# A change to a kernel

A Trainium2 kernel in raw Bass. Each change is traced through the code before it is run; then its result is given, and at the end why.

## The inputs

The reference program's inputs, by name, type and shape:

~~~text
x: float32 [4, 512, 512]
ctx_2048: float32 [4, 64, 512]
mask_BxS2_bk0: bool [4, 64]
L0_attn_Wq: float32 [2048, 512]
L0_attn_Wk: float32 [512, 512]
L0_attn_Wv: float32 [512, 512]
L0_attn_Wo: float32 [512, 2048]
L0_ffn_router_weight: float32 [8, 512]
L0_ffn_router_bias: float32 [8]
L0_ffn_gate_up_proj: float32 [8, 512, 1024]
L0_ffn_gate_up_proj_bias: float32 [8, 1024]
L0_ffn_down_proj: float32 [8, 512, 512]
L0_ffn_down_proj_bias: float32 [8, 512]
~~~

## The kernel

This version passes the check below. Parts that the changes do not touch are left out, as marked.

~~~python
from contextlib import ExitStack
import numpy as np
import concourse.bass as bass
from concourse import mybir
F32 = mybir.dt.float32
F32R = mybir.dt.float32r
U32 = mybir.dt.uint32
U8 = mybir.dt.uint8
I32 = mybir.dt.int32
BF16 = mybir.dt.bfloat16
ALU = mybir.AluOpType
ACT = mybir.ActivationFunctionType
AX = mybir.AxisListType
P = 128
B, L, D = 4, 512, 512
T = B * L
TT = T // P
# ... lines 18 to 21 left out
MEM = 64
E, I = 8, 512
# ... lines 24 to 32 left out
TILE = 256
NT = 2 * T // TILE + E - 1
REGIONS = E * T // TILE + NT
NX = NT - E
ROW = D + E
# ... lines 38 to 50 left out
def ln_stats(nc, dve, s, norms):
# ... lines 52 to 57 left out
    for pre, t, src, stats, mv, var_eps in norms:
        k = t % 2
        dve.wait_ge(s[pre + "aggr_done"], t + 1)
        nc.vector.tensor_scalar(var_eps[:, k, 0:1], mv[:, k, 1:2], EPS, None, ALU.add).then_inc(s[pre + "eps_done"], 1)
        nc.vector.tensor_scalar(var_eps[:, k, 1:2], mv[:, k, 0:1], -1.0, None, ALU.mult).then_inc(s[pre + "eps_done"], 1)
def ln_norm(nc, pool, s, pre, t, src, dst, var_eps, half, rstd):
# ... lines 64 to 67 left out
    nc.gpsimd.tensor_scalar(dst, src, var_eps[:, k, 1:2], rstd[:, k:k + 1], ALU.add, ALU.mult).then_inc(s[pre + "norm_done"], 1)
def decoder_layer(nc, x, ctx, ctx_cols, mem_mask, wqkv, wo_rows, router_cols, router_b, gu_w, gu_b, down_w, down_b,
                  cos_t, sin_t, causal_t, ident_t, iota_t, out):
    stack = ExitStack()
    with stack:
# ... lines 73 to 76 left out
        x_res = sb("x_res", [P, TT, D])
# ... lines 78 to 89 left out
        xn = [sa("xn_hi", [P, DC, T], F32R), sa("xn_lo", [P, DC, T], F32R)]
# ... lines 91 to 326 left out
        def dve_masked(dve, n, hb):
            wait(dve, s["ptrans_done"], 3 * n - 6)
            for i in (3, 2, 1, 0):
# ... lines 330 to 334 left out
                nc.vector.tensor_tensor_reduce(
                    out=probs[:, hb, P_AT[i]:P_AT[i] + (i + 1) * P], in0=S_BANK[k][:, at:at + (i + 1) * P],
                    in1=causal[:, (QB - 1 - i) * P:L], scale=-HD ** -0.5, scalar=-NEG, op0=ALU.add, op1=ALU.min,
# ... lines 338 to 371 left out
        def dve_oadd(dve, n, odd, pairs_before):
# ... lines 373 to 375 left out
            nc.vector.tensor_tensor(o_f[r:r + HD, :], O_BANK[0:HD, :], o_part, ALU.add).then_inc(s["oadd_done"], 1)
# ... lines 377 to 379 left out
        def dve_woacc(dve, m, b, t, src=WO_BANK):
            dve.wait_ge(s["wo_done"], 4 * m + t + 1)
            tile = x_res[:, b * QB + t, :]
            nc.vector.tensor_tensor(tile, src[:, :], tile, ALU.add).then_inc(s["wo_out_done"], 1)
# ... lines 384 to 427 left out
        def pool_rope(pool, m, r, mb):
# ... lines 429 to 432 left out
            nc.gpsimd.tensor_tensor(rope[0:rows, (mb + r) % 2, :], rope[0:rows, (mb + r) % 2, :], rot[0:rows, :], ALU.add).then_inc(s["rope_sum"], 1)
        def pool_norm(pool, n, hb):
            pool.wait_ge(s["recip_done"], n + 1)
            settled(pool)
            for i in (3, 2, 1, 0):
                row = probs[:, hb, P_AT[i]:P_AT[i] + (i + 1) * P]
                nc.gpsimd.tensor_scalar(row, row, row_inv[:, hb, i:i + 1], 0.0, ALU.mult, ALU.add).then_inc(s["pnorm_done"], 1)
# ... lines 440 to 479 left out
        with nc.Block() as block:
# ... lines 481 to 496 left out
            def _(pe):
                pe.wait_ge(s["ident_in"], 16)
                pe.wait_ge(s["zero_done"], 4)
                for t in range(TT):
# ... lines 501 to 515 left out
                pe.wait_ge(s["ln_lo"], TT)
# ... lines 517 to 528 left out
            def _(act):
# ... lines 530 to 533 left out
                for t in range(TT):
# ... lines 535 to 556 left out
            def _(dve):
# ... lines 558 to 564 left out
                for t in range(TT + 3):
                    if t < TT:
# ... lines 567 to 598 left out
            def _(pool):
                nc.gpsimd.memset(half[:, :], -0.5).then_inc(s["half_done"], 1)
                pool.wait_ge(s["half_done"], 1)
                for t in range(TT):
# ... lines 603 to 622 left out
        h_rows = nc.dram_tensor("h_rows", (T, ROW), F32, kind="Internal").ap()
# ... lines 624 to 629 left out
        mask_u8 = st("mask_u8", [P, B * MEM], U8)
# ... lines 631 to 647 left out
        iota = st("iota", [P, E])
        logits = st("logits", [P, 2, E])
        top = st("top", [P, TT, 8])
        top_at = st("top_at", [P, TT, 8], U32)
        top_f = st("top_f", [P, TT, 2])
        g_exp = st("g_exp", [P, TT, 2])
        g_den = st("g_den", [P, TT])
        g_w = st("g_w", [P, TT, 2])
        one_hot = st("one_hot", [P, TT, 2, E])
        pick = st("pick", [P, TT, 2, E])
        share = st("share", [P, TT, E])
        chosen = st("chosen", [P, TT, E], BF16)
        place = st("place", [P, QB, E])
        placed = st("placed", [P, QB, 2, E])
        pos = st("pos", [P, TT, 2], U32)
        pos_hi = st("pos_hi", [P, 2, 2 * QB], U32)
        pos_f = st("pos_f", [P, 2, 2 * QB])
        tok_id = st("tok_id", [P, TT])
        row_iota = st("row_iota", [P, 1])
        lane_iota = st("lane_iota", [P, P])
# ... lines 668 to 670 left out
        empty_id = st("empty_id", [P, NT, 2])
        tile_row = st("tile_row", [P, NX, 2])
        row_hot = st("row_hot", [P, 2 * NT], F32R)
        empty = st("empty", [P, 2 * NT])
        expert_row = st("expert_row", [P, 1])
        before_me = st("before_me", [P, P], BF16)
        ones = st("ones", [P, P], BF16)
        e_start = st("e_start", [P, E + 1])
        e_rows = st("e_rows", [P, E + 1])
        e_iota = st("e_iota", [P, E + 1])
        t_iota = st("t_iota", [P, NT])
        k_tile = st("k_tile", [P, E - 1])
        upto = st("upto", [P, E + 1, E + 1])
        count = st("count", [P, E + 1])
        over = st("over", [P, E + 1, E - 1])
        n_tiles = st("n_tiles", [P, E + 1])
        summed = st("summed", [P, E + 1, E + 1])
        tiles_to = st("tiles_to", [P, E + 1])
        tiles_from = st("tiles_from", [P, E + 1])
        shift = st("shift", [P, E + 1])
        passed = st("passed", [P, NX, E])
        tile_e = st("tile_e", [P, NX])
        tile_hot = st("tile_hot", [P, NT, E + 1])
        shifted = st("shifted", [P, NX, E + 1])
        tile_shift = st("tile_shift", [P, NX])
        tile_w = st("tile_w", [P, NX], I32)
        first_row = st("first_row", [P, E, 2])
        gu_raw = st("gu_raw", [P, IB, DC, 2, P])
        dn_raw = st("dn_raw", [P, IB, D])
        gu = [st("gu_hi", [P, IB, DC, 2, P], F32R), st("gu_lo", [P, IB, DC, 2, P], F32R)]
        dn = [st("dn_hi", [P, IB, D], F32R), st("dn_lo", [P, IB, D], F32R)]
        bias_raw = st("bias_raw", [P, 2, IB, 2])
        bias = st("bias", [P, 2, IB, 2])
        bias_add = st("bias_add", [P, IB, 2])
        down_raw = st("down_raw", [P, D])
        down_bias = st("down_bias", [P, D], F32R)
        expert_hot = st("expert_hot", [P, NT], F32R)
        idx = st("idx", [P, 2 * NT], U32)
        xg = st("xg", [P, 2, 2, ROW])
        xts = [st("xt_hi", [P, 2, DC, TILE], F32R), st("xt_lo", [P, 2, DC, TILE], F32R)]
        sh_mul = st("sh_mul", [P, 2, E])
        sh = st("sh", [P, 3, 2])
        gate = st("gate", [P, 2, TILE])
        up = st("up", [P, 2, TILE])
        sig = st("sig", [P, 2, TILE])
        act_st = [st("act_hi", [P, 2, TILE], F32R), st("act_lo", [P, 2, TILE], F32R)]
        y = ctx_raw
        names2 = []
# ... lines 719 to 725 stand in the diff
                   "rank_mm", "down_in", "down_hi", "down_lo", "row_done", "lane_done", "slots_mm", "slots_done", "hot_first", "hot_done", "idx_mm", "empty_done", "idx_done", "place_done", "pos_done", "h_in0", "h_in1", "h_in2", "h_in3", "share_in", "acc_in",
                   "count_mm", "table", "table_done",
                   "gu_in0", "gu_in1", "gu_in2", "gu_in3", "dn_in0", "dn_in1", "dn_in2", "dn_in3", "b_in0", "b_in1", "rows_in0", "rows_in1",
                   "gu_hi_done", "gu_lo_first", "gu_lo_done", "dn_hi_done", "dn_lo_done", "bias_add_done", "bias_done", "shm_done", "sh_done",
                   "xtr", "xt_hi_done", "xt_lo_done", "gu_mm", "gate_done", "up_done", "sig_done", "glu_done", "act_done",
                   "ah_done", "al_done", "dn_mm", "y_first", "ys_done", "y_add"]
        CONSTS = 16
        z = {name: sem("z_" + name) for name in names2}
        M_TR, M_SC, A_TR, A_OUT, H_TR, H_LOG, RANK, SLOTS = bank
        LATE_IDX = bank[5]
        IDX_AT = P
        def pe_m_trans(pe, t):
            pe.wait_ge(z["m_norm_done"], t + 1)
            wait(pe, z["mt_done"], t)
            for c in range(DC):
                last = nc.tensor.transpose(M_TR[:, c * P:(c + 1) * P], ln_t[:, t % 2, c * P:(c + 1) * P], ident[:, :])
            last.then_inc(z["mt_tr"], 1)
        def pe_m_scores(pe, t):
            if t == 0:
                pe.wait_ge(z["ctx_t_in"], 16)
            pe.wait_ge(z["mt_done"], t + 1)
            wait(pe, z["m1"], t)
            for c in range(DC):
                last = nc.tensor.matmul(M_SC[:, 0:MEM], xt[:, c, :], ctx_t[:, t // QB, c, :], start=(c == 0), stop=(c == DC - 1))
            last.then_inc(z["msc_done"], 1)
        def pe_a_trans(pe, t):
            pe.wait_ge(z["mexp_done"], t + 1)
            wait(pe, z["at_lo"], t)
            nc.tensor.transpose(A_TR[0:MEM, 0:P], m_sc[:, t % 2, :], ident[:, :]).then_inc(z["at_tr"], 1)
        def pe_read(pe, t):
            if t % QB == 0:
                pe.wait_ge(z["ctx_lo_done"], t // QB + 1)
            pe.wait_ge(z["at_lo"], t + 1)
            wait(pe, z["x_mem"], t)
            nc.tensor.matmul(A_OUT[:, :], a_st[:, :], ctx_hi[:, t // QB, :], start=True, stop=False)
            nc.tensor.matmul(A_OUT[:, :], a_st[:, :], ctx_lo[:, t // QB, :], start=False, stop=True).then_inc(z["read_done"], 1)
        def pe_h_trans(pe, t):
            pe.wait_ge(z["h_norm_done"], t + 1)
            wait(pe, z["ht_done"], t)
            for c in range(DC):
                last = nc.tensor.transpose(H_TR[:, c * P:(c + 1) * P], ln_h[:, t % H_BUFS, c * P:(c + 1) * P], ident[:, :])
            last.then_inc(z["ht_tr"], 1)
        def pe_logits(pe, t):
            if t == 0:
                pe.wait_ge(z["rw_in"], 16)
            pe.wait_ge(z["ht_done"], t + 1)
            wait(pe, z["l1"], t)
# ... lines 773 to 775 left out
        def pe_rank(pe, q):
            if q == 0:
                pe.wait_ge(z["const_done"], CONSTS - 1)
# ... lines 779 to 782 left out
            nc.tensor.matmul(to, before_me[:, :], chosen[:, t0:t0 + QB, :], start=True, stop=False)
            for t in range(t0 + QB - 1):
                n = QB if t < t0 else t0 + QB - 1 - t
                last = nc.tensor.matmul(to[:, QB - n:QB, :], ones[:, :], chosen[:, t:t + 1, :].to_broadcast([P, n, E]),
                                        start=False, stop=(t == t0 + QB - 2))
            last.then_inc(z["rank_mm"], 1)
            if q == B - 1:
                for t in range(TT):
                    last = nc.tensor.matmul(H_LOG[:, 0:E], ones[:, :], chosen[:, t, :], start=(t == 0), stop=(t == TT - 1))
# ... lines 792 to 803 left out
        def pe_idx_rest(pe):
            pe.wait_ge(z["hot_done"], 2)
            nc.tensor.matmul(LATE_IDX[:, 0:2 * NX], slots[:, :], row_hot[:, 2 * E:2 * NT], start=True, stop=True).then_inc(z["idx_mm"], 1)
# ... lines 807 to 809 left out
        def dve_first_tiles(dve):
            dve.wait_ge(z["const_done"], CONSTS - 1)
            nc.vector.tensor_tensor(tile_hot[:, 0:E, :], e_iota[:, :].unsqueeze(1).to_broadcast([P, E, E + 1]),
                                    t_iota[:, 0:E].unsqueeze(2).to_broadcast([P, E, E + 1]), ALU.is_equal).then_inc(z["hot_first"], 1)
            nc.vector.tensor_scalar(row_hot[:, 0:2 * E], first_row[:, :, :].rearrange("p e h -> p (e h)"), row_iota[:, 0:1], None,
                                    ALU.is_equal).then_inc(z["hot_first"], 1)
            nc.vector.tensor_scalar(expert_hot[:, 0:E], t_iota[:, 0:E], expert_row[:, 0:1], None, ALU.is_equal).then_inc(z["hot_first"], 1)
        def dve_idx(dve, mm, lo, hi, src):
            dve.wait_ge(z["idx_mm"], mm)
            dve.wait_ge(z["const_done"], CONSTS)
            nc.vector.scalar_tensor_tensor(out=empty[:, lo:hi], in0=src, scalar=0.0, in1=empty_id[:, :, :].rearrange("p t h -> p (t h)")[:, lo:hi],
                                           op0=ALU.is_equal, op1=ALU.mult).then_inc(z["empty_done"], 1)
            dve.wait_ge(z["empty_done"], mm)
            nc.vector.scalar_tensor_tensor(out=idx[:, lo:hi], in0=src, scalar=-1.0, in1=empty[:, lo:hi],
                                           op0=ALU.add, op1=ALU.add).then_inc(z["idx_done"], 1)
# ... lines 825 to 837 left out
            nc.scalar.activation(m_sc[:, k, :], m_sc[:, k, :], ACT.Exp, bias=m_neg[:, k, 1:2], accum_out=m_neg[:, k, 2:3]).then_inc(z["mexp_done"], 1)
        def act_at(act, t):
            act.wait_ge(z["at_tr"], t + 1)
            wait(act, z["read_done"], t)
            act_split(a_st[0:MEM, :], A_TR[0:MEM, 0:P], z["at_hi"])
        def act_ht(act, t):
            act.wait_ge(z["ht_tr"], t + 1)
            wait(act, z["log_done"], t - 1)
            nc.scalar.activation(ht[:, t % 2, :, :], H_TR[:, :].rearrange("p (c n) -> p c n", c=DC), ACT.Copy).then_inc(z["ht_done"], 1)
        def act_gate_exp(act, q):
            act.wait_ge(z["diff_done"], 2 * q + 1)
            t0 = q * QB
            nc.scalar.activation(g_exp[:, t0:t0 + QB, 1], g_exp[:, t0:t0 + QB, 0], ACT.Exp).then_inc(z["gexp_done"], 1)
        def dve_logits(dve, t):
            dve.wait_ge(z["log_done"], t + 1)
            wait(dve, z["topi_done"], t - 1)
            nc.vector.tensor_tensor(logits[:, t % 2, :], H_LOG[:, 0:E], rb[:, :], ALU.add).then_inc(z["l1"], 1)
        def dve_m_scores(dve, t):
            b, k = t // QB, t % 2
            dve.wait_ge(z["msc_done"], t + 1)
            wait(dve, z["at_tr"], t - 1)
            nc.vector.tensor_tensor_reduce(out=m_sc[:, k, :], in0=M_SC[:, 0:MEM], in1=mask_add[:, b, :], scale=M_SCALE, scalar=NEG,
                                           op0=ALU.add, op1=ALU.max, accum_out=m_neg[:, k, 0:1]).then_inc(z["m1"], 1)
        def dve_m_neg(dve, t):
            k = t % 2
            dve.wait_ge(z["m1"], t + 1)
            nc.vector.tensor_scalar(m_neg[:, k, 1:2], m_neg[:, k, 0:1], -1.0, None, ALU.mult).then_inc(z["m3"], 1)
        def dve_top(dve, t):
            dve.wait_ge(z["l1"], t + 1)
            nc.vector.max(top[:, t, :], logits[:, t % 2, :]).then_inc(z["top_done"], 1)
        def dve_top_at(dve, t):
            dve.wait_ge(z["top_done"], t + 1)
            nc.vector.max_index(top_at[:, t, :], top[:, t, :], logits[:, t % 2, :]).then_inc(z["topi_done"], 1)
        def dve_m_sum(dve, t):
            k = t % 2
            dve.wait_ge(z["mexp_done"], t + 1)
            wait(dve, z["x_mem"], t - 1)
            nc.vector.reciprocal(m_inv[:, k, 0:1], m_neg[:, k, 2:3]).then_inc(z["msum_inv"], 1)
        def dve_m_inv(dve, t):
            k = t % 2
            dve.wait_ge(z["msum_inv"], t + 1)
            nc.vector.tensor_tensor(m_inv[:, k, 1:2], m_inv[:, k, 0:1], valid[:, t // QB:t // QB + 1], ALU.mult).then_inc(z["m_inv_done"], 1)
        def dve_q_diff(dve, q):
            t0, t1 = q * QB, q * QB + QB
            dve.wait_ge(z["topi_done"], t1)
            nc.vector.tensor_tensor(g_exp[:, t0:t1, 0], top[:, t0:t1, 1], top[:, t0:t1, 0], ALU.subtract).then_inc(z["diff_done"], 1)
            nc.vector.tensor_copy(top_f[:, t0:t1, :], top_at[:, t0:t1, 0:2]).then_inc(z["diff_done"], 1)
        def dve_q_hot(dve, q):
            t0, t1 = q * QB, q * QB + QB
            if q == 0:
                dve.wait_ge(z["small_in"], 48)
            dve.wait_ge(z["diff_done"], 2 * q + 2)
            nc.vector.tensor_tensor(one_hot[:, t0:t1, :, :].rearrange("p t j e -> p (t j) e"),
                                    top_f[:, t0:t1, :].rearrange("p t j -> p (t j)").unsqueeze(2).to_broadcast([P, 2 * QB, E]),
                                    iota[:, :].unsqueeze(1).to_broadcast([P, 2 * QB, E]), ALU.is_equal).then_inc(z["gate_step"], 1)
            dve.wait_ge(z["gexp_done"], q + 1)
            nc.vector.tensor_scalar(g_den[:, t0:t1], g_exp[:, t0:t1, 1], 1.0, None, ALU.add).then_inc(z["gate_step"], 1)
            dve.wait_ge(z["gate_step"], 5 * q + 1)
            nc.vector.tensor_tensor(chosen[:, t0:t1, :], one_hot[:, t0:t1, 0, :], one_hot[:, t0:t1, 1, :], ALU.add).then_inc(z["sel_done"], 1)
            dve.wait_ge(z["gate_step"], 5 * q + 2)
            nc.vector.reciprocal(g_w[:, t0:t1, 0], g_den[:, t0:t1]).then_inc(z["gate_step"], 1)
        def dve_q_share(dve, q):
            t0, t1 = q * QB, q * QB + QB
            dve.wait_ge(z["gate_step"], 5 * q + 3)
            nc.vector.tensor_tensor(g_w[:, t0:t1, 1], g_w[:, t0:t1, 0], g_exp[:, t0:t1, 1], ALU.mult).then_inc(z["gate_step"], 1)
            dve.wait_ge(z["gate_step"], 5 * q + 4)
            nc.vector.tensor_tensor(pick[:, t0:t1, :, :].rearrange("p t j e -> p (t j) e"),
                                    one_hot[:, t0:t1, :, :].rearrange("p t j e -> p (t j) e"),
                                    g_w[:, t0:t1, :].rearrange("p t j -> p (t j)").unsqueeze(2).to_broadcast([P, 2 * QB, E]), ALU.mult).then_inc(z["gate_step"], 1)
            dve.wait_ge(z["gate_step"], 5 * q + 5)
            nc.vector.tensor_tensor(share[:, t0:t1, :], pick[:, t0:t1, 0, :], pick[:, t0:t1, 1, :], ALU.add).then_inc(z["share_done"], 1)
        def dve_q_place(dve, q):
            t0, t1 = q * QB, q * QB + QB
            dve.wait_ge(z["rank_mm"], q + 1)
            nc.vector.tensor_tensor(place[:, :, :], RANK[:, 0:QB * E].rearrange("p (t e) -> p t e", t=QB),
                                    e_start[:, 0:E].unsqueeze(1).to_broadcast([P, QB, E]), ALU.add).then_inc(z["place_done"], 1)
            dve.wait_ge(z["place_done"], 3 * q + 1)
            for j in range(2):
                last = nc.vector.tensor_tensor(placed[:, :, j, :], one_hot[:, t0:t1, j, :], place[:, :, :], ALU.mult)
                last.then_inc(z["place_done"], 1)
            dve.wait_ge(z["place_done"], 3 * q + 3)
            with nc.allow_low_precision(reason="whole numbers below 2**15, summed in float32"):
                nc.vector.reduce_sum(pos[:, t0:t1, :].rearrange("p t j -> p (t j)"), placed[:, :, :, :].rearrange("p t j e -> p (t j) e"),
                                     AX.X).then_inc(z["pos_done"], 1)
        def dve_q_rows(dve, q):
            here = pos[:, q * QB:(q + 1) * QB, :].rearrange("p t j -> p (t j)")
            dve.wait_ge(z["pos_done"], 4 * q + 1)
            nc.vector.tensor_scalar(pos_hi[:, 0, :], here, 7, None, ALU.logical_shift_right).then_inc(z["pos_done"], 1)
            nc.vector.tensor_scalar(pos_hi[:, 1, :], here, P - 1, None, ALU.bitwise_and).then_inc(z["pos_done"], 1)
            dve.wait_ge(z["pos_done"], 4 * q + 3)
            wait(dve, z["lane_done"], 2 * QB * q)
            nc.vector.tensor_copy(pos_f[:, :, :], pos_hi[:, :, :]).then_inc(z["pos_done"], 1)
            dve.wait_ge(z["pos_done"], 4 * q + 4)
            wait(dve, z["slots_mm"], q)
            nc.vector.tensor_tensor(at_row[:, :, :], lane_iota[:, :].unsqueeze(1).to_broadcast([P, 2 * QB, P]),
                                    pos_f[:, 0, :].unsqueeze(2).to_broadcast([P, 2 * QB, P]), ALU.is_equal).then_inc(z["row_done"], 1)
        def pool_q_lanes(pool, q):
            pool.wait_ge(z["pos_done"], 4 * q + 4)
            wait(pool, z["slots_mm"], q)
            for n in range(2 * QB):
                t = q * QB + n // 2
                nc.gpsimd.tensor_scalar(at_lane[:, n, :], lane_iota[:, :], pos_f[:, 1, n:n + 1], tok_id[:, t:t + 1],
                                        ALU.is_equal, ALU.mult).then_inc(z["lane_done"], 1)
        def dve_q_lanes(dve, q):
            for n in range(2 * QB):
                t = q * QB + n // 2
                nc.vector.tensor_scalar(at_lane[:, n, :], lane_iota[:, :], pos_f[:, 1, n:n + 1], tok_id[:, t:t + 1],
                                        ALU.is_equal, ALU.mult).then_inc(z["lane_done"], 1)
        def dve_table(dve):
# ... lines 947 to 954 left out
            then(nc.vector.tensor_tensor(over[:, :, :], count[:, :].unsqueeze(2).to_broadcast([P, E1, X]),
                                         k_tile[:, :].unsqueeze(1).to_broadcast([P, E1, X]), ALU.is_gt))
# ... lines 957 to 961 left out
            then(nc.vector.tensor_tensor(passed[:, :, :], tiles_to[:, 0:E].unsqueeze(1).to_broadcast([P, NX, E]),
                                         t_iota[:, 0:NX].unsqueeze(2).to_broadcast([P, NX, E]), ALU.is_le))
            nc.vector.scalar_tensor_tensor(out=shift[:, :], in0=tiles_from[:, :], scalar=-float(TILE // P), in1=e_rows[:, :],
                                           op0=ALU.mult, op1=ALU.add).then_inc(z["table"], 1)
# ... lines 966 to 968 left out
            then(nc.vector.tensor_tensor(tile_hot[:, E:NT, :], e_iota[:, :].unsqueeze(1).to_broadcast([P, NX, E1]),
                                         tile_e[:, :].unsqueeze(2).to_broadcast([P, NX, E1]), ALU.is_equal))
            then(nc.vector.tensor_tensor(shifted[:, :, :], tile_hot[:, E:NT, :], shift[:, :].unsqueeze(1).to_broadcast([P, NX, E1]), ALU.mult))
            then(nc.vector.reduce_sum(tile_shift[:, :], shifted[:, :, :], AX.X))
            then(nc.vector.scalar_tensor_tensor(out=tile_row[:, :, 0], in0=t_iota[:, 0:NX], scalar=float(TILE // P), in1=tile_shift[:, :],
                                                op0=ALU.mult, op1=ALU.add))
            then(nc.vector.tensor_scalar(tile_row[:, :, 1], tile_row[:, :, 0], 1.0, None, ALU.add))
            nc.vector.tensor_scalar(row_hot[:, 2 * E:2 * NT], tile_row[:, :, :].rearrange("p t h -> p (t h)"), row_iota[:, 0:1], None,
                                    ALU.is_equal).then_inc(z["hot_done"], 1)
            nc.vector.tensor_scalar(expert_hot[:, E:NT], tile_e[:, :], expert_row[:, 0:1], None, ALU.is_equal).then_inc(z["hot_done"], 1)
# ... lines 979 to 981 left out
        def dve_x_mem(dve, t):
            dve.wait_ge(z["read_done"], t + 1)
            dve.wait_ge(z["m_inv_done"], t + 1)
            nc.vector.scalar_tensor_tensor(out=x_res[:, t, :], in0=A_OUT[:, :], scalar=m_inv[:, t % 2, 1:2], in1=x_res[:, t, :],
                                           op0=ALU.mult, op1=ALU.add).then_inc(z["x_mem"], 1)
        M_AT, EXP_AT, READ_AT, ADD_AT, H_AT, TOP_AT = range(1, 7)
        ROUNDS = TT + TOP_AT + 3
        def on(step, k, t_of):
            if 0 <= k - t_of < TT:
# ... lines 991 to 1019 left out
        def pool_rows(pool, tau):
            k = tau % 2
            if tau == 0:
                for n in range(H_BUFS):
                    pool.wait_ge(z[f"h_in{n}"], 16 * TT // H_BUFS)
                pool.wait_ge(z["share_in"], 16 * B)
                pool.wait_ge(z["const_done"], CONSTS)
# ... lines 1027 to 1031 left out
            for h in range(2):
                nc.gpsimd.indirect_dma_start(out=xg[:, k, h, :], out_offset=None, in_=h_rows,
                                             in_offset=bass.IndirectOffsetOnAxis(ap=idx[:, 2 * tau + h:2 * tau + h + 1], axis=0),
                                             bounds_check=T - 1, oob_is_err=False).then_inc(z[f"rows_in{k}"], 16)
        def pool_y(pool, tau):
# ... lines 1037 to 1041 left out
            for h in range(2):
                nc.gpsimd.indirect_dma_start(out=out_rows, out_offset=bass.IndirectOffsetOnAxis(ap=idx[:, 2 * tau + h:2 * tau + h + 1], axis=0),
                                             in_=y[:, 2 * k + h, :], in_offset=None, bounds_check=T - 1, oob_is_err=False,
                                             compute_op=ALU.add).then_inc(z["y_add"], 16)
# ... lines 1046 to 1063 left out
        def dve_bias(dve, tau):
            k = tau % 2
            dve.wait_ge(z[f"b_in{k}"], 16 * (tau // 2 + 1))
            nc.vector.tensor_tensor(bias[:, k, :, :], bias_raw[:, k, :, :], bias_add[:, :, :], ALU.add).then_inc(z["bias_done"], 1)
        def dve_shares(dve, tau):
            k = tau % 2
            dve.wait_ge(z[f"rows_in{k}"], 32 * (tau // 2 + 1))
            nc.vector.tensor_tensor(sh_mul[:, :, :], xg[:, k, :, D:D + E], tile_hot[:, tau:tau + 1, 0:E].to_broadcast([P, 2, E]),
# ... lines 1072 to 1076 left out
        def pe_rows(pe, tau):
            k = tau % 2
            pe.wait_ge(z[f"rows_in{k}"], 32 * (tau // 2 + 1))
            for half_ in range(2):
                wait(pe, z["xt_lo_done"], 2 * (tau - 1) + half_ + 1)
                for c in range(2):
                    for h in range(2):
                        at = (2 * c + h) * P
                        cc = 2 * half_ + c
                        last = nc.tensor.transpose(XT[half_][:, at:at + P], xg[:, k, h, cc * P:(cc + 1) * P], ident[:, :])
# ... lines 1087 to 1099 left out
        def pe_gu(pe, u):
# ... lines 1101 to 1106 left out
            for side in range(2):
                first = True
                for c in range(DC):
                    for sp_, mp in PASSES:
                        last = nc.tensor.matmul(GU_BANK[u % 3][:, side * TILE:(side + 1) * TILE], gu[sp_][:, ib, c, side, :], xts[mp][:, k, c, :],
# ... lines 1112 to 1129 left out
                    last = nc.tensor.matmul(Y_BANK[n % 3][:, :], act_st[sp_][:, w, h * P:(h + 1) * P], dn[mp][:, ib, :],
                                            start=False, stop=(ib == IB - 1 and (sp_, mp) == PASSES[-1]))
                if h == 0 and ib == IB - 1:
                    last.then_inc(z["y_first"], 1)
            last.then_inc(z["dn_mm"], 1)
        def dve_gu(dve, u):
            tau, ib = divmod(u, IB)
            k, w = tau % 2, u % 2
            if ib == 0:
                dve.wait_ge(z["bias_done"], tau + 1)
            dve.wait_ge(z["gu_mm"], 2 * u + 2)
            nc.vector.tensor_scalar(gate[:, w, :], GU_BANK[u % 3][:, 0:TILE], bias[:, k, ib, 0:1], LIMIT, ALU.add, ALU.min).then_inc(z["gate_done"], 1)
            wait(dve, z["al_done"], u - 1)
            nc.vector.tensor_scalar(up[:, w, :], GU_BANK[u % 3][:, TILE:2 * TILE], bias[:, k, ib, 1:2], LIMIT + 1.0, ALU.add, ALU.min).then_inc(z["up_done"], 1)
        def dve_act(dve, u):
            w = u % 2
            dve.wait_ge(z["sig_done"], u + 1)
            nc.vector.tensor_tensor(sig[:, w, :], sig[:, w, :], gate[:, w, :], ALU.mult).then_inc(z["glu_done"], 1)
            dve.wait_ge(z["glu_done"], u + 1)
            nc.vector.scalar_tensor_tensor(out=up[:, w, :], in0=up[:, w, :], scalar=1.0 - LIMIT, in1=sig[:, w, :],
                                           op0=ALU.max, op1=ALU.mult).then_inc(z["act_done"], 1)
        def dve_al(dve, u):
            w = u % 2
            dve.wait_ge(z["ah_done"], u + 1)
            dve_lo(act_st[1][:, w, :], up[:, w, :], act_st[0][:, w, :], z["al_done"])
        def act_sigmoid(act, u):
            w = u % 2
            act.wait_ge(z["gate_done"], u + 1)
            wait(act, z["act_done"], u - 1)
            nc.scalar.activation(sig[:, w, :], gate[:, w, :], ACT.Sigmoid, scale=ALPHA).then_inc(z["sig_done"], 1)
        def act_hi(act, u):
            w = u % 2
            act.wait_ge(z["act_done"], u + 1)
            wait(act, z["dn_mm"], u - 1)
            act_split(act_st[0][:, w, :], up[:, w, :], z["ah_done"])
        def act_y(act, tau):
            k = tau % 2
            act.wait_ge(z["sh_done"], tau + 1)
            wait(act, z["y_add"], 32 * (tau - 1))
            for h in range(2):
                if h == 0:
                    act.wait_ge(z["y_first"], tau + 1)
                else:
                    act.wait_ge(z["dn_mm"], IB * (tau + 1))
                nc.scalar.activation(y[:, 2 * k + h, :], Y_BANK[(2 * tau + h) % 3][:, :], ACT.Copy, scale=sh[:, tau % 3, h:h + 1]).then_inc(z["ys_done"], 1)
        NU = NT * IB
        with nc.Block() as block:
# ... lines 1177 to 1184 stand in the diff
                sp.dma_start(rb[:, :], router_b.rearrange("(o e) -> o e", o=1).partition_broadcast(P)).then_inc(z["small_in"], 16)
                sp.dma_start(iota[:, :], iota_t).then_inc(z["small_in"], 16)
                sp.wait_ge(z["const_done"], 1)
                for at in (0, 32):
                    sp.dma_start(down_raw[at:at + E, :], down_b).then_inc(z["down_in"], 16)
                for u in range(IB):
                    sp_gu(sp, 0, u)
                    sp_dn(sp, 0, u)
                def share_rows(q):
                    sp.wait_ge(z["share_done"], q + 1)
                    sp.dma_start(h_rowsr[:, q * QB:(q + 1) * QB, D:ROW], share[:, q * QB:(q + 1) * QB, :]).then_inc(z["share_in"], 16)
                for t in range(TT):
                    sp.wait_ge(z["h_norm_done"], t + 1)
                    sp.dma_start(h_rowsr[:, t, 0:D], ln_h[:, t % H_BUFS, :]).then_inc(z[f"h_in{t % H_BUFS}"], 16)
                    if t % QB == QB - 1:
                        b = t // QB
                        sp.dma_start(outr[:, b * QB:(b + 1) * QB, :], x_res[:, b * QB:(b + 1) * QB, :]).then_inc(z["acc_in"], 16)
                        if b >= 2:
                            share_rows(b - 2)
                    if t >= TT - FIRST_LO:
                        sp_gu(sp, 1, t - TT + IB + FIRST_LO)
                share_rows(B - 2)
                share_rows(B - 1)
                experts = {tau: tau for tau in range(E)}
                for u in range(IB + FIRST_LO, NU + IB - 1):
                    if u < NU:
                        if u == E * IB:
                            sp.wait_ge(z["table_done"], 1)
                        if u % IB == 0 and u >= E * IB:
                            experts[u // IB] = sp.value_load(tile_w[0:1, u // IB - E:u // IB - E + 1], min_val=0, max_val=E - 1)
                        sp_gu(sp, experts[u // IB], u)
                    sp_dn(sp, experts[(u - IB + 1) // IB], u - IB + 1)
                sp.wait_ge(z["y_add"], 32 * NT)
            @block.tensor
            def _(pe):
                for k in range(ROUNDS):
                    on(lambda t: pe_m_trans(pe, t), k, M_AT)
                    on(lambda t: pe_a_trans(pe, t), k, READ_AT)
                    on(lambda t: pe_h_trans(pe, t), k, H_AT)
                    on(lambda t: pe_m_scores(pe, t), k, M_AT)
                    on(lambda t: pe_read(pe, t), k, READ_AT)
                    on(lambda t: pe_logits(pe, t), k, H_AT)
                    on_q(lambda q: pe_rank(pe, q), k, 1)
                    on_q(lambda q: pe_slots(pe, q), k, 3)
                pe.wait_ge(z["mt_done"], TT)
                pe.wait_ge(z["m1"], TT)
                pe.wait_ge(z["x_mem"], TT)
                pe_idx_first(pe)
                pe.wait_ge(z["l1"], TT)
# ... lines 1234 to 1237 left out
                for u in range(NU):
# ... lines 1239 to 1244 left out
                    if ib == IB - 1 and tau + 2 < NT:
                        pe_rows(pe, tau + 2)
            @block.scalar
            def _(act):
                for k in range(ROUNDS):
                    on(lambda t: act_mt(act, t), k, M_AT)
                    if k == M_AT:
                        act_ctx(act, 0)
                    on(lambda t: act_at(act, t), k, READ_AT)
                    on(lambda t: act_ht(act, t), k, H_AT)
                    on(lambda t: act_m_exp(act, t), k, EXP_AT)
                    if M_AT < k < M_AT + B:
                        act_ctx(act, k - M_AT)
                    on_q(lambda q: act_gate_exp(act, q), k, 0)
                    if TOP_AT < k <= TOP_AT + IB:
                        act_gu_hi(act, k - TOP_AT - 1)
                    if k == TOP_AT + IB + 1:
                        act_dn_hi(act, 0)
                    if k == H_AT:
                        act.wait_ge(z["down_in"], 32)
                        act_split(down_bias[:, :], down_raw[:, :], z["down_hi"])
                act_slots(act)
                act_rows(act, 0)
                for u in range(NU):
                    tau, ib = divmod(u, IB)
                    act_sigmoid(act, u)
                    if u + IB < NU:
                        act_gu_hi(act, u + IB)
                    act_hi(act, u)
                    if u + 1 < NU:
                        act_dn_hi(act, u + 1)
                    if ib == 2 and tau + 1 < NT:
                        act_rows(act, tau + 1)
                    if ib == 1 and tau:
                        act_y(act, tau - 1)
                act_y(act, NT - 1)
            @block.vector
            def _(dve):
                for k in range(ROUNDS):
                    if k == 0:
                        nc.vector.memset(count[:, :], 0.0).then_inc(z["bias_add_done"], 1)
                        nc.vector.memset(bias_add[:, :, 0:1], 0.0).then_inc(z["bias_add_done"], 1)
                        nc.vector.memset(bias_add[:, :, 1:2], 1.0).then_inc(z["bias_add_done"], 1)
                    on(lambda t: dve_m_scores(dve, t), k, EXP_AT)
                    on_q(lambda q: dve_q_hot(dve, q), k, 1)
                    on(lambda t: dve_m_neg(dve, t), k, EXP_AT)
                    on_q(lambda q: dve_q_share(dve, q), k, 2)
                    on(lambda t: dve_x_mem(dve, t), k, ADD_AT)
                    norms = [("m_", k, x_res[:, k, :], stats, mv, var_eps)] if k < TT else []
                    t = k - ADD_AT
                    if 0 <= t < TT:
                        dve.wait_ge(z["x_mem"], t + 1)
# ... lines 1297 to 1303 stand in the diff
                        nc.vector.reduce_max(valid[:, :], mask_f[:, :, :], AX.X).then_inc(z["mask_tab"], 1)
                        dve.wait_ge(z["mask_tab"], 3)
# ... lines 1306 to 1312 stand in the diff
                    on(lambda t: dve_logits(dve, t), k, TOP_AT)
                    on(lambda t: dve_top(dve, t), k, TOP_AT)
                    on(lambda t: dve_top_at(dve, t), k, TOP_AT)
                    on_q(lambda q: dve_q_diff(dve, q), k, 0)
                    on(lambda t: dve_m_sum(dve, t), k, EXP_AT)
                    on_q(lambda q: dve_q_place(dve, q), k, 2)
                    on_q(lambda q: dve_q_rows(dve, q), k, 2)
                    on_q(lambda q: dve_q_lanes(dve, q) if q >= B // 2 else None, k, 2)
                    on(lambda t: dve_m_inv(dve, t), k, EXP_AT)
                    if k == TOP_AT:
                        dve.wait_ge(z["down_hi"], 1)
                        nc.vector.tensor_tensor(down_bias[32:2 * 32, :], down_raw[32:2 * 32, :], down_bias[32:2 * 32, :].bitcast(F32),
                                                ALU.subtract).then_inc(z["down_lo"], 1)
                dve_idx(dve, 1, 0, 2 * E, SLOTS[:, IDX_AT:IDX_AT + 2 * E])
                dve.wait_ge(z["bias_add_done"], 4)
                dve_bias(dve, 0)
                dve_rows(dve, 0)
                dve.wait_ge(z["hot_first"], 3)
                dve_shares(dve, 0)
                dve_table(dve)
                for u in range(NU):
                    tau, ib = divmod(u, IB)
                    dve_gu(dve, u)
                    if u == 0:
                        dve_idx(dve, 2, 2 * E, 2 * NT, LATE_IDX[:, 0:2 * NX])
                    if u + IB - 1 < NU:
                        dve_gu_lo(dve, u + IB - 1)
                    dve_act(dve, u)
                    dve_dn_lo(dve, u)
                    dve_al(dve, u)
                    if ib == 2 and tau + 1 < NT:
                        dve_rows(dve, tau + 1)
                        dve_shares(dve, tau + 1)
                    if ib == 3 and tau + 1 < NT:
# ... lines 1347 to 1367 stand in the diff
                        ln_norm(nc, pool, z, "m_", k, x_res[:, k, :], ln_t[:, k % 2, :], var_eps, half, rstd)
                    t = k - ADD_AT
                    if 0 <= t < TT:
# ... lines 1371 to 1376 stand in the diff
                    if k in FIRST_LO_AT:
                        pool_first_lo(pool, FIRST_LO_AT.index(k))
                pool_rows(pool, 0)
                pool_rows(pool, 1)
                for tau in range(NT):
                    if tau + 2 < NT:
                        pool_rows(pool, tau + 2)
                    pool_y(pool, tau)
def _laid_out(inputs):
    x, ctx = inputs["x"], inputs["ctx_2048"]
    wq, wk, wv, wo = (inputs[f"L0_attn_W{n}"] for n in "qkvo")
    router, gate_up = inputs["L0_ffn_router_weight"], inputs["L0_ffn_gate_up_proj"]
    by_group = np.concatenate([w.reshape(GROUPS, -1, D) for w in (wq, wk, wv)], axis=1)
    return {
        "x": x,
        "ctx": ctx,
        "ctx_cols": ctx.reshape(B, MEM, DC, P).transpose(3, 0, 2, 1),
        "mask": inputs["mask_BxS2_bk0"],
        "wqkv": by_group.reshape(GROUPS, 3 * P, DC, P).transpose(0, 3, 2, 1).reshape(GROUPS * P, DC, 3 * P),
        "wo_rows": wo.reshape(D, GROUPS, 2, P).transpose(1, 3, 2, 0).reshape(GROUPS * P, 2, D),
        "router_cols": router.reshape(E, DC, P).transpose(2, 1, 0),
        "router_bias": inputs["L0_ffn_router_bias"],
        "gate_up": gate_up.reshape(E, DC, P, IB, P, 2).transpose(0, 3, 2, 1, 5, 4).reshape(E * IB * P, DC, 2, P),
        "gate_up_bias": inputs["L0_ffn_gate_up_proj_bias"],
        "down": inputs["L0_ffn_down_proj"],
        "down_bias": inputs["L0_ffn_down_proj_bias"],
    }
def _constants():
    inv = (1.0 / 10000.0 ** (np.arange(0, HD, 2, dtype=np.float32) / HD)).astype(np.float32)
    angle = (np.arange(L, dtype=np.float32)[:, None] * inv[None, :]).astype(np.float32)
    row = (np.arange(P) % HD) // 2
    sign = np.where(np.arange(P) % 2 == 0, -1.0, 1.0)[:, None]
    cos = np.cos(angle.astype(np.float64)).T[row].astype(np.float32)
    sin = (np.sin(angle.astype(np.float64)).T[row] * sign).astype(np.float32)
    causal = np.where(np.arange(L)[None, :] - (L - P) <= np.arange(P)[:, None], 0.0, NEG).astype(np.float32)
    iota = np.broadcast_to(np.arange(E, dtype=np.float32), (P, E)).copy()
    return {"cos": cos, "sin": sin, "causal": causal, "ident": np.eye(P, dtype=np.float32), "iota": iota}
def kernel(**inputs):
    import concourse.bacc as bacc
    from concourse.bass_utils import run_bass_kernel_spmd
    nc = bacc.Bacc("TRN2", target_bir_lowering=False, num_devices=1, dynamic_dma_scratch_size=1024)
    arrays, args = {}, []
    for name, a in _laid_out({name: np.asarray(a) for name, a in inputs.items()}).items():
        arrays[f"in_{name}"] = np.ascontiguousarray(a)
    for name, a in _constants().items():
        arrays[f"const_{name}"] = a
    for name, a in arrays.items():
        args.append(nc.dram_tensor(name, a.shape, mybir.dt.from_np(a.dtype), kind="ExternalInput").ap())
# ... lines 1425 to 1428 left out
~~~

## The check

Each version is built for the chip and then run in the instruction-level simulator with its race detector on. The run must end, and the outputs must be finite and agree with the reference within bounds. A version can fail by a data race, a semaphore race, a deadlock, NaN or inf, wrong values, a read of memory that it has not written, or a refusal by the build. The simulator fills memory that was never written with NaN and refuses most reads of bytes that still belong to an earlier tile.

## Change 1, to the kernel above

~~~diff
--- before.py
+++ after.py
@@ -719,7 +719,7 @@
         for pre in ("m_", "h_"):
             names2 += [pre + e for e in ("stat_done", "aggr_done", "eps_done", "rstd_done", "norm_done")]
         names2 += ["mem_in", "rw_in", "small_in", "ctx_hi_done", "ctx_lo_done", "ctx_t_in",
-                   "mask_tab",
+                   "mask_tab", "mask_in",
                    "mt_tr", "mt_done", "msc_done", "m1", "m3", "mexp_done", "msum_inv", "m_inv_done", "at_tr", "at_hi", "at_lo",
                    "read_done", "x_mem", "ht_tr", "ht_done", "log_done", "l1", "top_done", "topi_done",
                    "const_done", "diff_done", "gexp_done", "gate_step", "sel_done", "share_done",
@@ -885,7 +885,7 @@
         def dve_q_hot(dve, q):
             t0, t1 = q * QB, q * QB + QB
             if q == 0:
-                dve.wait_ge(z["small_in"], 48)
+                dve.wait_ge(z["small_in"], 32)
             dve.wait_ge(z["diff_done"], 2 * q + 2)
             nc.vector.tensor_tensor(one_hot[:, t0:t1, :, :].rearrange("p t j e -> p (t j) e"),
                                     top_f[:, t0:t1, :].rearrange("p t j -> p (t j)").unsqueeze(2).to_broadcast([P, 2 * QB, E]),
@@ -1177,8 +1177,8 @@
             @block.sync
             def _(sp):
                 ctx_tokens = ctx.rearrange("b m d -> m b d")
+                sp.dma_start(mask_u8[:, :], mem_mask.rearrange("(o b) m -> o (b m)", o=1).partition_broadcast(P)).then_inc(z["mask_in"], 16)
                 sp.dma_start(ctx_t[:, :, :, :], ctx_cols).then_inc(z["ctx_t_in"], 16)
-                sp.dma_start(mask_u8[:, :], mem_mask.rearrange("(o b) m -> o (b m)", o=1).partition_broadcast(P)).then_inc(z["small_in"], 16)
                 sp.dma_start(rw[:, :, :], router_cols).then_inc(z["rw_in"], 16)
                 for half_ in range(2):
                     sp.dma_start(ctx_raw[half_ * MEM:(half_ + 1) * MEM, :, :], ctx_tokens).then_inc(z["mem_in"], 16)
@@ -1297,7 +1297,7 @@
                         norms.append(("h_", t, x_res[:, t, :], stats_h, mv_h, var_eps_h))
                     ln_stats(nc, dve, z, norms)
                     if k == M_AT:
-                        dve.wait_ge(z["small_in"], 48)
+                        dve.wait_ge(z["mask_in"], 16)
                         nc.vector.tensor_copy(mask_f[:, :, :], mask_u8[:, :].rearrange("p (b m) -> p b m", b=B)).then_inc(z["mask_tab"], 1)
                         dve.wait_ge(z["mask_tab"], 1)
                         nc.vector.tensor_scalar(mask_add[:, :, :], mask_f[:, :, :], -1.0, -MASKED / M_SCALE, ALU.add, ALU.mult).then_inc(z["mask_tab"], 1)
@@ -1306,7 +1306,8 @@
                     if k == READ_AT:
                         dve_first_tiles(dve)
                     if k == EXP_AT:
-                        dve.wait_ge(z["small_in"], 48)
+                        dve.wait_ge(z["small_in"], 32)
+                        dve.wait_ge(z["const_done"], CONSTS)
                         nc.vector.tensor_tensor(upto[:, :, :], e_iota[:, :].unsqueeze(1).to_broadcast([P, E + 1, E + 1]),
                                                 e_iota[:, :].unsqueeze(2).to_broadcast([P, E + 1, E + 1]), ALU.is_le).then_inc(z["bias_add_done"], 1)
                     on(lambda t: dve_at(dve, t), k, READ_AT)
@@ -1347,21 +1348,6 @@
                         dve_bias(dve, tau + 1)
             @block.gpsimd
             def _(pool):
-                nc.gpsimd.memset(down_raw[:, :], 0.0).then_inc(z["const_done"], 1)
-                for view, steps, base, by_row in ((tok_id[:, :], [[P, TT]], 1, 1), (e_start[:, :], [[T, E + 1]], 0, 0), (e_rows[:, :], [[T // P, E + 1]], TILE // P, 0),
-                                                   (first_row[:, :, :], [[T // P, E], [1, TILE // P]], 0, 0),
-                                                   (e_iota[:, :], [[1, E + 1]], 0, 0), (t_iota[:, :], [[1, NT]], 0, 0), (k_tile[:, :], [[TILE, E - 1]], TILE, 0),
-                                                   (row_iota[:, :], [[0, 1]], 0, 1), (lane_iota[:, :], [[1, P]], 0, 0),
-                                                   (empty_id[:, :, :], [[0, NT], [P, 2]], T + 1, 1), (expert_row[:, :], [[0, 1]], 0, 1)):
-                    nc.gpsimd.iota(view, steps, base=base, channel_multiplier=by_row,
-                                   allow_small_or_imprecise_dtypes=True).then_inc(z["const_done"], 1)
-                pool.wait_ge(z["const_done"], 12)
-                nc.gpsimd.tensor_scalar(expert_row[32:2 * 32, :], expert_row[32:2 * 32, :], -32.0, None, ALU.add).then_inc(z["const_done"], 1)
-                pool.wait_ge(z["const_done"], 13)
-                nc.gpsimd.memset(ones[:, :], 1.0).then_inc(z["const_done"], 1)
-                pool.wait_ge(z["const_done"], 14)
-                nc.gpsimd.affine_select(before_me[:, :], ones[:, :], [[1, P]], ALU.is_gt, 0.0, base=0, channel_multiplier=-1).then_inc(z["const_done"], 1)
-                nc.gpsimd.memset(xg[:, :, :, :], 0.0).then_inc(z["const_done"], 1)
                 for k in range(ROUNDS):
                     if k < TT:
                         wait(pool, z["mt_tr"], k - 1)
@@ -1371,6 +1357,22 @@
                         wait(pool, z["ht_tr"], t + 1 - H_BUFS)
                         wait(pool, z[f"h_in{t % H_BUFS}"], 16 * (t // H_BUFS))
                         ln_norm(nc, pool, z, "h_", t, x_res[:, t, :], ln_h[:, t % H_BUFS, :], var_eps_h, half, rstd_h)
+                    if k == M_AT:
+                        nc.gpsimd.memset(down_raw[:, :], 0.0).then_inc(z["const_done"], 1)
+                        for view, steps, base, by_row in ((tok_id[:, :], [[P, TT]], 1, 1), (e_start[:, :], [[T, E + 1]], 0, 0), (e_rows[:, :], [[T // P, E + 1]], TILE // P, 0),
+                                                           (first_row[:, :, :], [[T // P, E], [1, TILE // P]], 0, 0),
+                                                           (e_iota[:, :], [[1, E + 1]], 0, 0), (t_iota[:, :], [[1, NT]], 0, 0), (k_tile[:, :], [[TILE, E - 1]], TILE, 0),
+                                                           (row_iota[:, :], [[0, 1]], 0, 1), (lane_iota[:, :], [[1, P]], 0, 0),
+                                                           (empty_id[:, :, :], [[0, NT], [P, 2]], T + 1, 1), (expert_row[:, :], [[0, 1]], 0, 1)):
+                            nc.gpsimd.iota(view, steps, base=base, channel_multiplier=by_row,
+                                           allow_small_or_imprecise_dtypes=True).then_inc(z["const_done"], 1)
+                        pool.wait_ge(z["const_done"], 12)
+                        nc.gpsimd.tensor_scalar(expert_row[32:2 * 32, :], expert_row[32:2 * 32, :], -32.0, None, ALU.add).then_inc(z["const_done"], 1)
+                        pool.wait_ge(z["const_done"], 13)
+                        nc.gpsimd.memset(ones[:, :], 1.0).then_inc(z["const_done"], 1)
+                        pool.wait_ge(z["const_done"], 14)
+                        nc.gpsimd.affine_select(before_me[:, :], ones[:, :], [[1, P]], ALU.is_gt, 0.0, base=0, channel_multiplier=-1).then_inc(z["const_done"], 1)
+                        nc.gpsimd.memset(xg[:, :, :, :], 0.0).then_inc(z["const_done"], 1)
                     if M_AT <= k < M_AT + B:
                         pool_ctx(pool, k - M_AT)
                     on_q(lambda q: pool_q_lanes(pool, q) if q < B // 2 else None, k, 2)
~~~

### Trace

1. The diff, in order.
 - Hunk 1 adds a semaphore name "mask_in" to `names2`.
 - Hunk 2 lowers the `small_in` wait in `dve_q_hot` (q == 0) from 48 to 32.
 - Hunk 3 moves the `mask_u8` load to the head of the sync queue and makes it increment `mask_in`.
 - Hunk 4 makes the mask build at k == M_AT wait on `mask_in` 16.
 - Hunk 5 makes the `upto` build at k == EXP_AT wait on `small_in` 32 and, newly, `const_done` CONSTS.
 - Hunks 6 and 7 move the Pool constants (memset of `down_raw`, eleven iotas, `expert_row` fix, `ones`, `before_me`, memset of `xg`) from before the round loop to round k == M_AT, after that round's `ln_norm`.

2. The new semaphore. `z = {name: sem("z_" + name) for name in names2}` creates it, and "mask_in" is not otherwise in the printed list. The Trainium skill's overview gives 256 semaphores per core. The printed `names2` holds about 103 entries with the new one. The first block's list is left out, so its share is not formed, but one more name is a small growth.

3. Does `small_in` still add up? Printed increments are `rb` (16), `iota` (16) and formerly `mask_u8` (16), total 48, matching the old waits. `rw` uses `rw_in`, `ctx_raw` uses `mem_in`, `ctx_t` uses `ctx_t_in`. The new total is 32, and both printed waits on it ask 32, the full total. The skill's DMA page warns that with two DMAs sharing a semaphore only the full count means landed; 32 is that full count. No printed wait still asks 48.

4. Mask load. `mask_u8` is written under `mask_in` by one DMA, and read by `tensor_copy(mask_f, mask_u8...)` after `dve.wait_ge(z["mask_in"], 16)`. One incrementer, full count. The load is the first instruction of the sync block and waits for nothing, so the wait is satisfiable. The remaining mask chain on `mask_tab` is unaltered.

5. Does anything read `rb` or `iota` without an order now that M_AT no longer waits on `small_in`? `rb` is read by `dve_logits`, placed at TOP_AT = 6. `iota` is read by `dve_q_hot`, later still, with its own wait. The vector queue passes `small_in` 32 at k = EXP_AT = 2, before either. Both are covered.

6. Constants counted. Memset of `down_raw` makes 1, eleven iotas (tok_id, e_start, e_rows, first_row, e_iota, t_iota, k_tile, row_iota, lane_iota, empty_id, expert_row) make 12, `expert_row` shift 13, `ones` 14, `before_me` 15, `xg` 16 = CONSTS. The inner waits 12, 13, 14 match the same sequence as before. The move reuses loop variable names `view, steps, base, by_row`; `k` and `t` are not overwritten by it.

7. The main question: formerly the constants preceded every `m_norm_done` on Pool, so any engine behind m_norm was ordered after most of them without naming `const_done`. Round 0 and round 1 norms now come first. Which readers depended on that?
 - `upto` reads `e_iota` at DVE k = 2. The old code waited only on `small_in`, which the iota does not touch; its order came through `msc_done` from m_norm 0. That path no longer carries it, because m_norm 0 now precedes the iota. The added `dve.wait_ge(z["const_done"], CONSTS)` closes it: 16 needs every increment.
 - `dve_first_tiles` at k = 3 reads `e_iota`, `t_iota`, `first_row`, `row_iota`, `expert_row`, with its own wait at 15, and behind the k = 2 wait.
 - `dve_q_place` (`e_start`), `dve_q_rows` (`lane_iota`), `dve_q_lanes` (`tok_id`), `dve_table` (`e_rows`, `k_tile`, `t_iota`): all need `topi_done` of a whole quarter or come after the rounds, so they sit after k = 2 on the DVE queue.
 - `dve_idx` reads `empty_id` after its own CONSTS wait.

8. Readers on other engines.
 - PE: `pe_rank` q == 0 waits `const_done` 15 before `before_me` and `ones`; later ranks are behind it on the queue. `row_hot`, `expert_hot` and `slots` are products of other engines, not constants.
 - Scalar: `act_split(down_bias, down_raw)` at H_AT waits `down_in` 32, which follows the DMAs that sync issues after `const_done` 1. Rows outside the DMAs come from the memset, the first `const_done` increment.
 - Could that `const_done` 1 be met by an iota before the memset finishes? The Trainium skill gives GpSimd as per-core FIFO and completion as all eight cores signalling; each core ends the memset share before the iota share, so the memset cannot signal after a later instruction has completed on all cores. Same answer for the 15 in PE.
 - Pool: `pool_q_lanes` reads `lane_iota` and `tok_id` behind Pool's own waits of 12 and 14, in later rounds. `pool_rows(0)` waits CONSTS before the gathers write `xg`.

9. Could moving the writes later put one after a consumer or writer of the same bytes? `down_raw` rows are written by sync only after `const_done` 1. `xg` is gathered after 16. `expert_row`, `ones`, `before_me` have no earlier writer. `count` and `bias_add` are memset by DVE, untouched.

10. Deadlock hunt. Pool k = 0: `ln_norm` for tile 0, needing DVE round 0 stats. Pool k = 1: `wait(pool, mt_tr, 0)`, `ln_norm` 1 needing DVE `ln_stats` of round 1, then constants with no foreign wait, then `pool_ctx(0)`.
 DVE round 1 needs no `const_done`; it needs `mask_in`, which is free. DVE round 2 needs `msc_done` 1: PE m_trans(0), scalar act_mt(0), `ctx_t_in`, none of which need constants. `ctx_t` is issued before sync's `const_done` wait. Then DVE waits 16, which Pool reaches at the end of its round 1 constants, before any Pool wait on DVE round 2.
 Sync's wait for 1 holds up `down_raw`, the gate/up weights and the later h rows. `down_raw` and the gate/up weights are first needed at H_AT = 5 and at k > TOP_AT by scalar, the h rows' stores by Pool at k = 8; Pool's constants need nothing from them. `ctx_raw`, used by `act_ctx(0)`, is loaded ahead of that wait. `rb` and `iota` also stand ahead of it, so the DVE wait on 32 does not circle.
 Middle round k = 6 and last round: no moved line executes there. No cycle appears. The bodies of `act_ctx`, `pool_ctx` and the left-out waits of `ln_norm` are not shown, but the diff does not alter them.

11. Legality. The same Pool instructions on the same SBUF tensors are issued, only later; no new operand appears, nor any PSUM one. The gpsimd `tensor_scalar` on `expert_row[32:64]` waits on 12, as the skill's cross-core caution about consecutive Pool instructions would ask.

12. Weighing: the riskiest access is DVE's read of `e_iota` for `upto` in round 2, whose implicit order was lost. It is closed by the new `dve.wait_ge(z["const_done"], CONSTS)`, and that wait also covers every later DVE reader. Counts on `small_in` and `mask_in` agree with their increments, and no wait cycle was found. What remains is left-out code reading a constant early on scalar or PE. The forecast is a pass.

Verdict before the run: it passes the check (chance of passing: 90 in 100).

### Result

The version passed the check. It also gave the right result on a Trainium2 chip.

## Why change 1 passed

A near version deadlocked:

~~~text
DeadlockException: Deadlock detected!
simulate(): machine quiescent with 10 timeline(s) still parked — deadlock:
  The program has branches, so an instruction said to be still to come may never run.
  Core 0: DVE is stuck at I-22182 (EventSemaphore, just before kernel.py:890): z_small_in (Sem161) is 32 and must be >= 48. Everything found on this core that adds to it has run; SP I-14726 (DMACopy, kernel.py:1186) is the last in program order.
[cut]
~~~

From that version to this one:

~~~diff
--- before.py
+++ after.py
@@ -886,5 +886,5 @@
             t0, t1 = q * QB, q * QB + QB
             if q == 0:
-                dve.wait_ge(z["small_in"], 48)
+                dve.wait_ge(z["small_in"], 32)
             dve.wait_ge(z["diff_done"], 2 * q + 2)
             nc.vector.tensor_tensor(one_hot[:, t0:t1, :, :].rearrange("p t j e -> p (t j) e"),
~~~

Moving `mask_u8` from `small_in` to `mask_in` takes one of the three 16-increments away from `small_in`. Only the `rb` and `iota` loads are left, so that semaphore ends at 32, and every wait on it must follow. Three waits asked for 48: the mask build (now `mask_in` 16), the `upto` build (now 32) and `dve_q_hot` at q == 0 (now 32).

The near version kept the third at 48. Its message says DVE is stuck with `z_small_in` at 32, "must be >= 48", and that everything found that adds to it has run. The differing line, `dve.wait_ge(z["small_in"], 32)`, is what prevents this. The deciding rule comes from code and message: a wait above the total of all increments never ends.

The other risk is order. In the kernel before the change, Pool issued the constants ahead of its norms, so `upto`, whose `msc_done` dependency came through `m_norm_done`, read `e_iota` behind them. Now the round 0 norm comes first. The added `dve.wait_ge(z["const_done"], CONSTS)` asks for 16, the sum of all sixteen increments, and orders that read and the later DVE readers. Pool reaches the sixteenth in its round M_AT = 1 without waiting on DVE's round 2, so the new wait closes no printed cycle. A version without that wait: not run.

The trace in hindsight. The forecast was right. Step 3 decided it: two increments of 16 remain, and both printed waits on `small_in` ask 32. That is the line the near version lacked. Step 7 closed the second risk, the lost order before `e_iota`, and step 10 the new wait's cycle. Recounted: 1 memset, 11 iotas, then 13 to 16 agree with CONSTS = 16. Step 10 rested on left-out bodies (`act_ctx`, `pool_ctx`, part of `ln_norm`) and said so. The load of `ctx_raw` ahead of sync's `const_done` wait is printed in the diff, and the `rb` and `iota` loads and the wait itself follow it in the listing with nothing left out. The result settles these doubts for the simulator, and the chip run gave the right result too.

To carry over. When one DMA is moved off a shared semaphore, recount the remaining increments and find every wait that asks for the old total. When constants move later on their engine, check each reader that was ordered behind them only through another semaphore.
